# A change to a kernel

A Trainium2 kernel in Tile for eight cores. Each change is traced through the code before it is run; then its result is given, and at the end why.

## The inputs

From the reference program:

~~~python
kernel_name = 'mk_recurrent_d1_jaxref_r4_9e49bf'
~~~

The reference program's inputs, by name, type and shape, before any split over the cores:

~~~text
L0_attn_hidden_states: bfloat16 [4, 512, 512]
L0_attn_slope_rate: bfloat16 [16, 1, 1]
L0_attn_w_qkv: bfloat16 [6144, 512]
L0_attn_w_gate: bfloat16 [2048, 512]
L0_attn_w_out: bfloat16 [512, 2048]
L0_attn_norm_w: bfloat16 [2048]
L0_ffn_router_weight: bfloat16 [64, 512]
L0_ffn_router_bias: bfloat16 [64]
L0_ffn_expert_bias: bfloat16 [64, 512]
~~~

## The kernel

This version passes the check below.

~~~python
import concourse.bass as bass
import concourse.tile as tile
from concourse import mybir
from concourse.libnrt import (
    PhysicalAddress,
    get_dma_mask_from_physical,
    logical_to_physical_core_id,
)
from concourse.masks import make_identity
BF = mybir.dt.bfloat16
F32 = mybir.dt.float32
ACT = mybir.ActivationFunctionType
ALU = mybir.AluOpType
AX = mybir.AxisListType
POOL = mybir.EngineType.Pool
NH = 8
NT = 4
LN_EPS = 1e-5
RMS_EPS = 1e-6
def input_shard_spec():
    return {
        "L0_attn_hidden_states": (("core_a", "core_b"), None, None),
        "L0_attn_slope_rate": ("hbm", None, None),
        "L0_attn_w_qkv": ("hbm", None),
        "L0_attn_w_gate": ("hbm", None),
                "L0_attn_norm_w": ("hbm",),
            }
def _target(arm, rank):
    lg = arm.logical
    phys = logical_to_physical_core_id(
        lg - lg % 8 + rank, arm.node_id_4, trn_type="TRN2"
    )
    pa = PhysicalAddress.from_phys(phys)
    return pa, get_dma_mask_from_physical(arm.pa.phys, phys)
def kernel(tc, ins, outs):
    nc = tc.nc
    x = ins["L0_attn_hidden_states"]
    slope = ins["L0_attn_slope_rate"]
    wqkv = ins["L0_attn_w_qkv"]
    wgate = ins["L0_attn_w_gate"]
    wout = ins["L0_attn_w_out"]
    normw = ins["L0_attn_norm_w"]
    rw = ins["L0_ffn_router_weight"]
    rb = ins["L0_ffn_router_bias"]
    eb = ins["L0_ffn_expert_bias"]
    out = outs[0]
    with (
        tc.sbuf_pool(name="const", bufs=1) as cp,
        tc.sbuf_pool(name="work", bufs=2) as wp,
        tc.psum_pool(name="ps", bufs=1) as pp,
        tc.manual_schedule(),
    ):
        _body(tc, cp, wp, pp, x, slope, wqkv, wgate, wout, normw, rw, rb, eb, out)
def _body(tc, cp, wp, pp, x, slope, wqkv, wgate, wout, normw, rw, rb, eb, out):
    nc = tc.nc
    xt = cp.tile([128, NT, 512], BF, name="xt")
    slf = cp.tile([128, 8], F32, name="slf")
    nc.gpsimd.dma_start(
        out=slf[:], in_=slope.rearrange("h a b -> (a b) h").to_broadcast([128, 8])
    )
    for t in range(NT):
        eng = (nc.sync, nc.scalar)[t % 2]
        eng.dma_start(out=xt[:, t, :], in_=x[0, t * 128 : (t + 1) * 128, :])
    wq = cp.tile([128, NH, 4, 384], BF, name="wq")
    wg = cp.tile([128, 4, 1024], BF, name="wg")
    wo = cp.tile([128, 2 * NH, 512], BF, name="wo")
    rwt = cp.tile([128, 4, 64], BF, name="rwt")
    rwl = cp.tile([64, 512], BF, name="rwl")
    rbt = cp.tile([128, 64], BF, name="rbt")
    nw8 = cp.tile([8, 128], BF, name="nw8")
    ebt = cp.tile([128, 512], BF, name="ebt")
    def load_head(h):
        nc.sync.dma_start(
            out=wq[:, h, :, :], in_=wqkv[h * 384 : (h + 1) * 384, :], transpose=True
        )
    def load_g(g):
        nc.sync.dma_start(
            out=wg[:, :, g * 512 : (g + 1) * 512],
            in_=wgate[g * 512 : (g + 1) * 512, :],
            transpose=True,
        )
    for h in range(2):
        nc.sync.dma_start(
            out=wq[:, h, :, 256:384],
            in_=wqkv[h * 384 + 256 : h * 384 + 384, :],
            transpose=True,
        )
    for h in range(2):
        nc.sync.dma_start(
            out=wq[:, h, :, 0:256],
            in_=wqkv[h * 384 : h * 384 + 256, :],
            transpose=True,
        )
    load_g(0)
    load_head(2)
    load_head(3)
    load_head(4)
    load_head(5)
    load_g(1)
    load_head(6)
    load_head(7)
    hb = nc.sync.partition_id() & 1
    nc.sync.dma_start(
        out=wo[:, 0:8, :],
        in_=wout[:, bass.ds(nc.sync.snap(hb * 1024), 1024)],
        transpose=True,
    )
    nc.sync.dma_start(
        out=wo[:, 8:16, :],
        in_=wout[:, bass.ds(nc.sync.snap(1024 - hb * 1024), 1024)],
        transpose=True,
    )
    warm = cp.tile([128, 512], BF, name="warm")
    nc.vector.memset(warm[:], 0.0)
    ident = cp.tile([128, 128], BF, name="ident")
    make_identity(nc, ident[:])
    ones_col = cp.tile([128, 1], BF, name="ones_col")
    nc.vector.memset(ones_col[:], 1.0)
    row0 = cp.tile([128, 128], BF, name="row0")
    nc.vector.memset(row0[:], 0.0)
    nc.vector.memset(row0[0:1, :], 1.0)
    wb = cp.tile([128, 2, 128], BF, name="wb")
    nc.vector.memset(wb[:, :, 64:128], 0.0)
    nc.vector.memset(ebt[64:128, :], 0.0)
    mhalf = cp.tile([128, 4], F32, name="mhalf")
    nc.vector.memset(mhalf[:], -0.5)
    dist = cp.tile([128, 256], F32, name="dist")
    nc.gpsimd.iota(
        dist[:, 0:128],
        pattern=[[-1, 128]],
        base=0,
        channel_multiplier=1,
        allow_small_or_imprecise_dtypes=True,
    )
    nc.gpsimd.iota(
        dist[:, 128:256],
        pattern=[[-1, 128]],
        base=-1,
        channel_multiplier=0,
        allow_small_or_imprecise_dtypes=True,
    )
    kdd = cp.tile([128, 1], F32, name="kdd")
    nc.vector.tensor_copy(kdd[:], dist[:, 127:128])
    nc.vector.tensor_scalar_min(dist[:, 0:128], dist[:, 0:128], 0.0)
    primed = cp.tile([128, 1], F32, name="primed")
    nc.scalar.activation(primed[:], mhalf[:, 0:1], ACT.Exp)
    nc.gpsimd.dma_start(out=rwl[:], in_=rw[:, :])
    nc.gpsimd.dma_start(
        out=rbt[:], in_=rb.rearrange("(a e) -> a e", a=1).to_broadcast([128, 64])
    )
    nc.gpsimd.dma_start(out=nw8[:], in_=normw.rearrange("(h e) -> h e", e=128))
    ps_warm = pp.tile([128, 512], F32, name="ps_warm", tag="sc", bufs=3)
    for i in range(9):
        if i == 5:
            pid_pe = nc.tensor.snap(nc.tensor.partition_id() & 1)
            own_pe = nc.tensor.snap(pid_pe * 256)
        nc.tensor.matmul(
            ps_warm[:], lhsT=warm[:, 0:128], rhs=warm[:], start=True, stop=True
        )
    st = cp.tile([128, NT, 6], F32, name="st")
    mv = cp.tile([128, NT, 2], F32, name="mv")
    rstd = cp.tile([128, NT], F32, name="rstd")
    ve = cp.tile([128, NT], F32, name="ve")
    xn = cp.tile([128, NT, 512], BF, name="xn")
    xnt = cp.tile([128, 4, 512], BF, name="xnt")
    mk = cp.tile([128, NH, 256], BF, name="mk")
    l128 = cp.tile([128, 8], F32, name="l128")
    kdec = cp.tile([128, 8], F32, name="kdec")
    nwh = cp.tile([128, 8], F32, name="nwh")
    def stats(t):
        nc.vector.bn_stats(out=st[:, t, :], in_=xt[:, t, :])
    def aggr(t):
        nc.vector.bn_aggr(out=mv[:, t, :], in_=st[:, t, :])
    def root(t):
        nc.vector.tensor_scalar(
            ve[:, t : t + 1], mv[:, t, 1:2], LN_EPS, None, op0=ALU.add
        )
        nc.gpsimd.tensor_tensor(
            out=rstd[:, t : t + 1],
            in0=ve[:, t : t + 1],
            in1=mhalf[:, 0:1],
            op=ALU.pow,
        )
    def apply(t):
        nc.vector.tensor_scalar(
            xn[:, t, :],
            xt[:, t, :],
            mv[:, t, 0:1],
            rstd[:, t : t + 1],
            op0=ALU.subtract,
            op1=ALU.mult,
        )
    def trans(t):
        ps_x = pp.tile([128, 4, 128], BF, name="ps_x", tag="proj", bufs=3)
        for k in range(4):
            nc.tensor.transpose(
                ps_x[:, k, :], xn[:, t, k * 128 : (k + 1) * 128], ident[:]
            )
        return ps_x
    def evac(t, ps_x):
        if t == 2:
            nc.vector.tensor_copy(xnt[:, :, t * 128 : (t + 1) * 128], ps_x[:])
        else:
            nc.scalar.copy(xnt[:, :, t * 128 : (t + 1) * 128], ps_x[:])
    def mk_exp(h):
        nc.scalar.activation(
            mk[:, h, 0:256], dist[:], ACT.Exp, scale=slf[:, h : h + 1]
        )
    def mk_fix(h):
        nc.gpsimd.affine_select(
            out=mk[:, h, 0:128],
            in_=mk[:, h, 0:128],
            pattern=[[1, 128]],
            compare_op=ALU.is_ge,
            fill=0.0,
            base=0,
            channel_multiplier=-1,
        )
    vv = cp.tile([128, NT, NH, 128], BF, name="vv")
    qT = cp.tile([128, NH, 512], BF, name="qT")
    kT = cp.tile([128, NH, 512], BF, name="kT")
    gw = cp.tile([128, NH, 512], BF, name="gw")
    hT = cp.tile([128, 2, NH, 256], BF, name="hT")
    sq = cp.tile([128, NH, 512], BF, name="sq")
    def v_part(ps, p, u, i):
        t = 2 * u + i
        for k in range(4):
            nc.tensor.matmul(
                ps[:, i, :, :],
                lhsT=xnt[:, k, t * 128 : (t + 1) * 128],
                rhs=wq[:, 2 * p : 2 * p + 2, k, 256:384],
                start=(k == 0),
                stop=(k == 3),
            )
    def v_tile(tag="proj"):
        return pp.tile([128, 2, 2, 128], F32, name="ps_v", tag=tag, bufs=3)
    def v_mm(p, u):
        ps = v_tile()
        v_part(ps, p, u, 0)
        v_part(ps, p, u, 1)
        return ps
    def v_act(p, u, ps):
        nc.scalar.activation(
            vv[:, 2 * u : 2 * u + 2, 2 * p : 2 * p + 2, :], ps[:], ACT.Silu
        )
    def proj(w):
        ps = pp.tile([128, 512], F32, name="ps_p", tag="proj", bufs=3)
        for k in range(4):
            nc.tensor.matmul(
                ps[:], lhsT=w(k), rhs=xnt[:, k, :], start=(k == 0), stop=(k == 3)
            )
        return ps
    def qk(h):
        for o, dst in ((128, kT), (0, qT)):
            ps = proj(lambda k: wq[:, h, k, o : o + 128])
            nc.scalar.activation(dst[:, h, :], ps[:], ACT.Silu)
    def gate_mm(h):
        ps = proj(lambda k: wg[:, k, h * 128 : (h + 1) * 128])
        tg = wp.tile([128, 512], F32, name="tg")
        nc.scalar.activation(tg[:], ps[:], ACT.Tanh, scale=0.5)
        return tg
    def gate_w(h, tg):
        nc.vector.tensor_scalar(
            gw[:, h, :], tg[:], 1.0, nwh[:, h : h + 1], op0=ALU.add, op1=ALU.mult
        )
    def gate(h):
        gate_w(h, gate_mm(h))
    nc.scalar.activation(l128[:], slf[:], ACT.Exp, scale=-128.0)
    nc.scalar.activation(kdec[:], slf[:], ACT.Exp, scale=kdd[:])
    for h in range(7):
        mk_exp(h)
    stats(0)
    stats(1)
    aggr(0)
    stats(2)
    root(0)
    aggr(1)
    stats(3)
    root(1)
    aggr(2)
    aggr(3)
    root(2)
    root(3)
    ps_r = pp.tile([128, 4, 64], BF, name="ps_r", tag="misc")
    for k in range(4):
        nc.tensor.transpose(
            ps_r[:, k, :], rwl[:, k * 128 : (k + 1) * 128], ident[0:64, 0:64]
        )
    ps_n = pp.tile([128, 8], BF, name="ps_n", tag="sc", bufs=3)
    nc.tensor.transpose(ps_n[:], nw8[:], ident[0:8, 0:8])
    xs = []
    for t in range(NT):
        apply(t)
        xs.append(trans(t))
        if t != 2:
            evac(t, xs[t])
        if t == 1:
            v0 = v_tile("sc")
            v_part(v0, 0, 0, 0)
        if t == 2:
            v_part(v0, 0, 0, 1)
    evac(2, xs[2])
    v1 = v_tile("sc")
    v_part(v1, 0, 1, 0)
    v_part(v1, 0, 1, 1)
    nc.vector.tensor_copy(rwt[:], ps_r[:])
    nc.vector.tensor_scalar(nwh[:], ps_n[:], 0.5, None, op0=ALU.mult)
    pid_v = nc.vector.partition_id() & 1
    own_v = nc.vector.snap(pid_v * 2)
    for h in range(7, NH):
        mk_exp(h)
    for h in range(NH):
        mk_fix(h)
    nc.gpsimd.dma_start(out=ebt[0:64, :], in_=eb[:, :])
    ps_k0 = proj(lambda k: wq[:, 0, k, 128:256])
    ps_q0 = proj(lambda k: wq[:, 0, k, 0:128])
    v_act(0, 0, v0)
    nc.scalar.activation(kT[:, 0, :], ps_k0[:], ACT.Silu)
    nc.scalar.activation(qT[:, 0, :], ps_q0[:], ACT.Silu)
    ps_l = pp.tile([128, 2, 64], F32, name="ps_l", tag="misc")
    for t in range(2):
        for k in range(4):
            nc.tensor.matmul(
                ps_l[:, t, :],
                lhsT=xnt[:, k, bass.ds(own_pe + t * 128, 128)],
                rhs=rwt[:, k, :],
                start=(k == 0),
                stop=False,
            )
        nc.tensor.matmul(
            ps_l[:, t, :], lhsT=row0[:], rhs=rbt[:], start=False, stop=True
        )
    mx = cp.tile([128, 2], F32, name="mx")
    nc.vector.reduce_max(mx[:], ps_l[:], axis=AX.X)
    nc.vector.tensor_scalar(mx[:], mx[:], -0.5, None, op0=ALU.mult)
    th = cp.tile([128, 2, 64], F32, name="th")
    den = cp.tile([128, 2, 64], F32, name="den")
    ex = cp.tile([128, 2, 64], F32, name="ex")
    se = cp.tile([128, 2], F32, name="se")
    for t in range(2):
        nc.scalar.activation(
            th[:, t, :],
            ps_l[:, t, :],
            ACT.Tanh,
            bias=mx[:, t : t + 1],
            scale=0.5,
        )
    nc.vector.tensor_scalar(den[:], th[:], -1.0, 1.0, op0=ALU.mult, op1=ALU.add)
    nc.vector.reciprocal(den[:], den[:])
    nc.vector.scalar_tensor_tensor(
        ex[:], th[:], 1.0, den[:], op0=ALU.add, op1=ALU.mult
    )
    nc.vector.reduce_sum(se[:], ex[:], axis=AX.X)
    m8 = cp.tile([128, 2, 8], F32, name="m8")
    rest = cp.tile([128, 2, 64], F32, name="rest")
    for t in range(2):
        nc.vector.max(out=m8[:, t, :], in_=ex[:, t, :])
        nc.vector.match_replace(
            out=rest[:, t, :],
            in_to_replace=m8[:, t, :],
            in_values=ex[:, t, :],
            imm_value=0.0,
        )
    rs = cp.tile([128, 2], F32, name="rs")
    nc.vector.reciprocal(rs[:], se[:])
    sw = cp.tile([128, 2], F32, name="sw")
    nc.vector.reduce_sum(sw[:], m8[:], axis=AX.X)
    nc.vector.tensor_mul(sw[:], sw[:], rs[:])
    nc.vector.tensor_sub(rest[:], ex[:], rest[:])
    for t in range(2):
        nc.vector.tensor_scalar(
            wb[:, t, 0:64], rest[:, t, :], rs[:, t : t + 1], None, op0=ALU.mult
        )
    wbt = cp.tile([128, 2, 128], BF, name="wbt")
    gg = cp.tile([128, 2, 512], BF, name="gg")
    def router_tr():
        ps_w = pp.tile([128, 2, 128], BF, name="ps_w", tag="misc")
        for t in range(2):
            nc.tensor.transpose(ps_w[:, t, :], wb[:, t, :], ident[:])
        nc.vector.tensor_copy(wbt[:], ps_w[:])
    def router_out(t):
        ps_f = pp.tile([128, 512], F32, name="ps_f", tag="misc")
        nc.tensor.matmul(
            ps_f[:], lhsT=wbt[:, t, :], rhs=ebt[:], start=True, stop=True
        )
        fp = wp.tile([128, 512], F32, name="fp")
        nc.vector.scalar_tensor_tensor(
            fp[:],
            xn[:, bass.ds(own_v + t, 1), :].rearrange("p a f -> p (a f)"),
            sw[:, t : t + 1],
            ps_f[:],
            op0=ALU.mult,
            op1=ALU.add,
        )
        return fp
    def router_silu(t, fp):
        nc.scalar.activation(gg[:, t, :], fp[:], ACT.Silu)
    def ktr(h):
        ps = pp.tile([128, 3, 128], BF, name="ps_k", tag="sc", bufs=3)
        for j in range(3):
            nc.tensor.transpose(
                ps[:, j, :], kT[:, h, j * 128 : (j + 1) * 128], ident[:]
            )
        kd = wp.tile([128, 3, 128], BF, name="kd")
        nc.scalar.activation(kd[:], ps[:], ACT.Copy, scale=kdec[:, h : h + 1])
        return kd
    def scores(h):
        qd = wp.tile([128, 3, 128], BF, name="qd")
        nc.vector.tensor_tensor(
            out=qd[:],
            in0=qT[:, h, 128:512].rearrange("p (a f) -> p a f", a=3),
            in1=mk[:, h : h + 1, 128:256].to_broadcast([128, 3, 128]),
            op=ALU.mult,
        )
        ps = pp.tile([128, 4, 128], F32, name="ps_a", tag="sc", bufs=3)
        for j in range(4):
            nc.tensor.matmul(
                ps[:, j, :],
                lhsT=kT[:, h, j * 128 : (j + 1) * 128],
                rhs=qT[:, h, j * 128 : (j + 1) * 128],
                start=True,
                stop=True,
            )
        pt = wp.tile([128, 4, 128], BF, name="pt")
        nc.vector.tensor_tensor(
            out=pt[:],
            in0=ps[:],
            in1=mk[:, h : h + 1, 0:128].to_broadcast([128, 4, 128]),
            op=ALU.mult,
        )
        return pt, qd
    def states(h, kd):
        ps = pp.tile([128, 3, 128], F32, name="ps_kv", tag="sc", bufs=3)
        for j in range(3):
            nc.tensor.matmul(
                ps[:, j, :], lhsT=kd[:, j, :], rhs=vv[:, j, h, :], start=True, stop=True
            )
        kv = wp.tile([128, 3, 128], BF, name="kv")
        nc.vector.tensor_copy(kv[:, 0, :], ps[:, 0, :])
        for j in (1, 2):
            nc.vector.scalar_tensor_tensor(
                kv[:, j, :],
                kv[:, j - 1, :],
                l128[:, h : h + 1],
                ps[:, j, :],
                op0=ALU.mult,
                op1=ALU.add,
            )
        return kv
    def mix(ps, h, blocks, pq, kv):
        pt, qd = pq
        c = blocks[0]
        for j in blocks:
            nc.tensor.matmul(
                ps[:, (j - c) * 128 : (j - c + 1) * 128],
                lhsT=vv[:, j, h, :],
                rhs=pt[:, j, :],
                start=(j == c),
                stop=(j == 0),
                skip_group_check=True,
            )
        for j in blocks:
            if j > 0:
                nc.tensor.matmul(
                    ps[:, (j - c) * 128 : (j - c + 1) * 128],
                    lhsT=kv[:, j - 1, :],
                    rhs=qd[:, j - 1, :],
                    start=False,
                    stop=True,
                    skip_group_check=True,
                )
    ps_ss = pp.tile([128, 8], F32, name="ps_ss", tag="ss")
    def av(h):
        ps = pp.tile([128, 512], F32, name="ps_o", tag="proj", bufs=3)
        mix(ps, h, range(4), pts[h], kvs[h])
        nc.vector.tensor_tensor(
            out=hT[:, :, h, :],
            in0=ps[:].rearrange("p (a f) -> p a f", a=2),
            in1=gw[:, h, :].rearrange("p (a f) -> p a f", a=2),
            op=ALU.mult,
        )
        nc.scalar.activation(sq[:, h, :], ps[:], ACT.Square)
    sqa = cp.tile([128, 512], F32, name="sqa")
    sqb = cp.tile([128, 512], BF, name="sqb")
    def add_sq(h):
        nc.gpsimd.tensor_tensor(
            out=sqb[:] if h == 6 else sqa[:],
            in0=sq[:, 0, :] if h == 1 else sqa[:],
            in1=sq[:, h, :],
            op=ALU.add,
        )
    def sums(src, first, last):
        for t in range(NT):
            nc.tensor.matmul(
                ps_ss[:, t : t + 1],
                lhsT=src[:, t * 128 : (t + 1) * 128],
                rhs=ones_col[:],
                start=(first and t == 0),
                stop=last,
                skip_group_check=True,
            )
    hx = cp.tile([128, NH, 256], BF, name="hx")
    ssr = cp.tile([128, NT], F32, name="ssr")
    ssb = cp.tile([128, NT], F32, name="ssb")
    PIECES = ((0, 0, 256), (0, 256, 512), (1, 0, 256), (1, 256, 384), (1, 384, 512))
    STORES = ((0, 0, 256), (0, 256, 512), (1, 0, 256), (1, 256, 512))
    stores = [cp.tile([128, 8, 256], BF, name=f"gath{i}") for i in range(4)]
    gath = stores[:3] + [stores[3][:, :, 0:128], stores[3][:, :, 128:256]]
    is0 = nc.sync.partition_id() == 0
    RG = [list(range(8))]
    pts = {}
    kvs = {}
    fps = {}
    for h in range(4):
        if h > 0:
            qk(h)
            kd = ktr(h)
            av(h - 1)
            pts[h] = scores(h)
        if h in fps:
            router_silu(h - 1, fps[h])
        if h == 0:
            v_act(0, 1, v1)
        gate(h)
        if h == 0:
            kd = ktr(h)
            pts[h] = scores(h)
            router_tr()
        if h < 2:
            fps[h + 1] = router_out(h)
        if h == 0:
            v_act(1, 0, v_mm(1, 0))
        else:
            v_act(1 + h // 2, h % 2, v_mm(1 + h // 2, h % 2))
        kvs[h] = states(h, kd)
        if h > 1:
            add_sq(h - 1)
    probe = cp.tile([1, 8], BF, name="probe")
    nc.gpsimd.tensor_copy(probe[:], hT[0:1, 0, 2, 0:8])
    with tc.collective(
        replica_groups=RG,
        shared_outs=[hx[:], ssr[:]] + [g_[:] for g_ in stores],
        sems=8,
    ) as cc:
        def send(dst, src, sem):
            for arm in tc.SwitchCoreId([POOL], n=256):
                rank = arm.logical % 8
                pa, mask = _target(arm, rank ^ 1)
                cc.remote_dma(
                    dst,
                    src(rank),
                    remote_sem=cc.sems[sem],
                    pid=pa.pnc,
                    routing_id=pa.rid,
                    dma_engine_mask=mask,
                )
        def send_heads(lo, hi, sem):
            send(hx[:, lo:hi, :], lambda rank: hT[:, 1 - rank % 2, lo:hi, :], sem)
        def send_ss():
            send(ssr[:], lambda rank: ssb[:], 2)
        ys = {}
        def oproj(i, heads, src, first=False, last=False):
            t, f0, f1 = PIECES[i]
            ps = ys[i][:, 0 : f1 - f0]
            for n, h in enumerate(heads):
                if src == "own":
                    lhsT = hT[
                        :, bass.ds(pid_pe, 1), h, t * 128 : (t + 1) * 128
                    ].rearrange("p a f -> p (a f)")
                    w = wo[:, h, f0:f1]
                else:
                    lhsT = hx[:, h, t * 128 : (t + 1) * 128]
                    w = wo[:, 8 + h, f0:f1]
                nc.tensor.matmul(
                    ps,
                    lhsT=lhsT,
                    rhs=w,
                    start=(first and n == 0),
                    stop=(last and n == len(heads) - 1),
                    skip_group_check=True,
                )
        for h in range(4, 8):
            qk(h)
            kd = ktr(h)
            av(h - 1)
            pts[h] = scores(h)
            if h == 4:
                send_heads(0, 2, 0)
                send_heads(2, 4, 0)
            if h == 6:
                send_heads(4, 6, 0)
            if h == 7:
                send_heads(6, 7, 1)
            tg = gate_mm(h)
            if h < 6:
                gate_w(h, tg)
            add_sq(h - 1)
            if h < 6:
                v_act(3, h % 2, v_mm(3, h % 2))
            kvs[h] = states(h, kd)
            if h >= 6:
                gate_w(h, tg)
        ys[0] = pp.tile([128, 512], F32, name="ps_y0", tag="misc")
        for i in (1, 2):
            ys[i] = pp.tile([128, 512], F32, name=f"ps_y{i}", tag="sc", bufs=3)
        cc.wait_inc(cc.sems[0], 48, acquire=[hx[:, 0:6, :]])
        oproj(0, range(6), "prt", first=True)
        halves = [
            pp.tile([128, 512], F32, name=f"ps_h{a}", tag="proj", bufs=3)
            for a in range(2)
        ]
        for a in range(2):
            mix(halves[a], 7, (2 * a, 2 * a + 1), pts[7], kvs[7])
        def last_h(a):
            nc.vector.tensor_tensor(
                out=hT[:, a, 7, :],
                in0=halves[a][:, 0:256],
                in1=gw[:, 7, 256 * a : 256 * a + 256],
                op=ALU.mult,
            )
        def last_sq(a):
            nc.scalar.activation(
                sq[:, 7, 256 * a : 256 * a + 256], halves[a][:, 0:256], ACT.Square
            )
        last_h(0)
        last_sq(1)
        last_sq(0)
        last_h(1)
        send_heads(7, 8, 1)
        oproj(1, range(6), "prt", first=True)
        sums(sqb, True, False)
        sums(sq[:, 7, :], False, True)
        nc.vector.tensor_copy(ssb[:], ps_ss[:, 0:NT])
        send_ss()
        oproj(0, range(8), "own")
        cc.wait_inc(cc.sems[1], 32, acquire=[hx[:, 6:8, :]])
        cc.wait_inc(cc.sems[2], 16, acquire=[ssr[:]])
        tot = cp.tile([128, 2], F32, name="tot")
        rr = cp.tile([128, 2], F32, name="rr")
        own2 = bass.ds(own_v, 2)
        nc.vector.tensor_add(tot[:], ssb[:, own2], ssr[:, own2])
        nc.vector.tensor_scalar(
            tot[:], tot[:], 1.0 / 2048, RMS_EPS, op0=ALU.mult, op1=ALU.add
        )
        nc.gpsimd.tensor_tensor(
            out=rr[:], in0=tot[:], in1=mhalf[:, 0:2], op=ALU.pow
        )
        oproj(0, (6, 7), "prt", last=True)
        oproj(1, range(8), "own")
        oproj(1, (6, 7), "prt", last=True)
        for i in (3, 4):
            ys[i] = pp.tile([128, 512], F32, name=f"ps_y{i}", tag="proj", bufs=3)
        for i in (2, 3, 4):
            oproj(i, range(8), "own", first=True)
            oproj(i, range(8), "prt", last=True)
        for i, (t, f0, f1) in enumerate(PIECES):
            t1 = wp.tile([128, f1 - f0], BF, name=f"t1{f1 - f0}")
            nc.vector.scalar_tensor_tensor(
                t1[:],
                ys[i][:, 0 : f1 - f0],
                rr[:, t : t + 1],
                gg[:, t, f0:f1],
                op0=ALU.mult,
                op1=ALU.mult,
            )
            nc.vector.tensor_tensor(
                out=gath[i][:, 0, :],
                in0=t1[:],
                in1=xt[:, bass.ds(own_v + t, 1), f0:f1].rearrange("p a f -> p (a f)"),
                op=ALU.add,
            )
        for arm in tc.SwitchCoreId([POOL], n=256):
            rank = arm.logical % 8
            pa, mask = _target(arm, 0)
            for i in range(len(PIECES)):
                if rank == 0:
                    cc.wait_inc(cc.sems[3 + i], 80, acquire=[gath[i][:, 1:8, :]])
                else:
                    cc.remote_dma(
                        gath[i][:, rank, :],
                        gath[i][:, 0, :],
                        remote_sem=cc.sems[3 + i],
                        pid=pa.pnc,
                        routing_id=pa.rid,
                        dma_engine_mask=mask,
                    )
        ov = out.rearrange("b (h t p) f -> t p (b h) f", h=2, t=2)
        for i, (t, f0, f1) in enumerate(STORES):
            nc.sync.dma_start(out=ov[t, :, :, f0:f1], in_=stores[i][:], cond=is0)
~~~

## The check

Each version is built for the chip and then run in the instruction-level simulator with its race detector on. The run must end, and the outputs must be finite and agree with the reference within bounds. A version can fail by a data race, a semaphore race, a deadlock, NaN or inf, wrong values, a read of memory that it has not written, or a refusal by the build. The simulator fills memory that was never written with NaN and refuses most reads of bytes that still belong to an earlier tile. Tile gives a tile its slot at its first write; tiles of one tag take their slots in the order in which the code first writes them, while other ready work may be reordered; a deadlock over slots is found when the kernel is built.

## Change 1, to the kernel above

~~~diff
--- before.py
+++ after.py
@@ -59,7 +59,7 @@
         out=slf[:], in_=slope.rearrange("h a b -> (a b) h").to_broadcast([128, 8])
     )
     for t in range(NT):
-        eng = (nc.sync, nc.scalar)[t % 2]
+        eng = nc.sync if t == 0 else nc.scalar
         eng.dma_start(out=xt[:, t, :], in_=x[0, t * 128 : (t + 1) * 128, :])
     wq = cp.tile([128, NH, 4, 384], BF, name="wq")
     wg = cp.tile([128, 4, 1024], BF, name="wg")
@@ -281,19 +281,20 @@
     aggr(3)
     root(2)
     root(3)
-    ps_r = pp.tile([128, 4, 64], BF, name="ps_r", tag="misc")
-    for k in range(4):
-        nc.tensor.transpose(
-            ps_r[:, k, :], rwl[:, k * 128 : (k + 1) * 128], ident[0:64, 0:64]
-        )
-    ps_n = pp.tile([128, 8], BF, name="ps_n", tag="sc", bufs=3)
-    nc.tensor.transpose(ps_n[:], nw8[:], ident[0:8, 0:8])
     xs = []
     for t in range(NT):
         apply(t)
         xs.append(trans(t))
         if t != 2:
             evac(t, xs[t])
+        if t == 0:
+            ps_r = pp.tile([128, 4, 64], BF, name="ps_r", tag="misc")
+            for k in range(4):
+                nc.tensor.transpose(
+                    ps_r[:, k, :], rwl[:, k * 128 : (k + 1) * 128], ident[0:64, 0:64]
+                )
+            ps_n = pp.tile([128, 8], BF, name="ps_n", tag="sc", bufs=3)
+            nc.tensor.transpose(ps_n[:], nw8[:], ident[0:8, 0:8])
         if t == 1:
             v0 = v_tile("sc")
             v_part(v0, 0, 0, 0)
@@ -337,42 +338,44 @@
     den = cp.tile([128, 2, 64], F32, name="den")
     ex = cp.tile([128, 2, 64], F32, name="ex")
     se = cp.tile([128, 2], F32, name="se")
-    for t in range(2):
-        nc.scalar.activation(
-            th[:, t, :],
-            ps_l[:, t, :],
-            ACT.Tanh,
-            bias=mx[:, t : t + 1],
-            scale=0.5,
-        )
-    nc.vector.tensor_scalar(den[:], th[:], -1.0, 1.0, op0=ALU.mult, op1=ALU.add)
-    nc.vector.reciprocal(den[:], den[:])
-    nc.vector.scalar_tensor_tensor(
-        ex[:], th[:], 1.0, den[:], op0=ALU.add, op1=ALU.mult
-    )
-    nc.vector.reduce_sum(se[:], ex[:], axis=AX.X)
+    rs = cp.tile([128, 2], F32, name="rs")
+    sw = cp.tile([128, 2], F32, name="sw")
     m8 = cp.tile([128, 2, 8], F32, name="m8")
     rest = cp.tile([128, 2, 64], F32, name="rest")
-    for t in range(2):
-        nc.vector.max(out=m8[:, t, :], in_=ex[:, t, :])
-        nc.vector.match_replace(
-            out=rest[:, t, :],
-            in_to_replace=m8[:, t, :],
-            in_values=ex[:, t, :],
-            imm_value=0.0,
-        )
-    rs = cp.tile([128, 2], F32, name="rs")
-    nc.vector.reciprocal(rs[:], se[:])
-    sw = cp.tile([128, 2], F32, name="sw")
-    nc.vector.reduce_sum(sw[:], m8[:], axis=AX.X)
-    nc.vector.tensor_mul(sw[:], sw[:], rs[:])
-    nc.vector.tensor_sub(rest[:], ex[:], rest[:])
-    for t in range(2):
-        nc.vector.tensor_scalar(
-            wb[:, t, 0:64], rest[:, t, :], rs[:, t : t + 1], None, op0=ALU.mult
-        )
     wbt = cp.tile([128, 2, 128], BF, name="wbt")
     gg = cp.tile([128, 2, 512], BF, name="gg")
+    def router_tanh():
+        for t in range(2):
+            nc.scalar.activation(
+                th[:, t, :],
+                ps_l[:, t, :],
+                ACT.Tanh,
+                bias=mx[:, t : t + 1],
+                scale=0.5,
+            )
+        nc.gpsimd.tensor_scalar(
+            den[:], th[:], -1.0, 1.0, op0=ALU.mult, op1=ALU.add
+        )
+        nc.gpsimd.tensor_scalar(th[:], th[:], 1.0, None, op0=ALU.add)
+        nc.gpsimd.tensor_tensor(out=ex[:], in0=th[:], in1=den[:], op=ALU.divide)
+    def router_topk():
+        nc.vector.reduce_sum(se[:], ex[:], axis=AX.X)
+        for t in range(2):
+            nc.vector.max(out=m8[:, t, :], in_=ex[:, t, :])
+            nc.vector.match_replace(
+                out=rest[:, t, :],
+                in_to_replace=m8[:, t, :],
+                in_values=ex[:, t, :],
+                imm_value=0.0,
+            )
+        nc.vector.reciprocal(rs[:], se[:])
+        nc.vector.reduce_sum(sw[:], m8[:], axis=AX.X)
+        nc.vector.tensor_mul(sw[:], sw[:], rs[:])
+        nc.vector.tensor_sub(rest[:], ex[:], rest[:])
+        for t in range(2):
+            nc.vector.tensor_scalar(
+                wb[:, t, 0:64], rest[:, t, :], rs[:, t : t + 1], None, op0=ALU.mult
+            )
     def router_tr():
         ps_w = pp.tile([128, 2, 128], BF, name="ps_w", tag="misc")
         for t in range(2):
@@ -516,22 +519,25 @@
             qk(h)
             kd = ktr(h)
             av(h - 1)
-            pts[h] = scores(h)
-        if h in fps:
-            router_silu(h - 1, fps[h])
         if h == 0:
             v_act(0, 1, v1)
-        gate(h)
+        if h == 2:
+            router_tr()
+        if h == 3:
+            router_silu(0, fps[0])
+        tg = gate_mm(h)
         if h == 0:
             kd = ktr(h)
-            pts[h] = scores(h)
-            router_tr()
-        if h < 2:
-            fps[h + 1] = router_out(h)
+        pts[h] = scores(h)
+        gate_w(h, tg)
         if h == 0:
-            v_act(1, 0, v_mm(1, 0))
-        else:
-            v_act(1 + h // 2, h % 2, v_mm(1 + h // 2, h % 2))
+            router_tanh()
+        if h == 1:
+            router_topk()
+        if h >= 2:
+            fps[h - 2] = router_out(h - 2)
+        p, u = (1, 0) if h == 0 else (1 + h // 2, h % 2)
+        v_act(p, u, v_mm(p, u))
         kvs[h] = states(h, kd)
         if h > 1:
             add_sq(h - 1)
@@ -580,10 +586,18 @@
                     skip_group_check=True,
                 )
         for h in range(4, 8):
+            if h == 7:
+                ys[0] = pp.tile([128, 512], F32, name="ps_y0", tag="misc")
             qk(h)
             kd = ktr(h)
             av(h - 1)
-            pts[h] = scores(h)
+            if h == 4:
+                router_silu(1, fps[1])
+            if h == 7:
+                cc.wait_inc(cc.sems[0], 48, acquire=[hx[:, 0:6, :]])
+                oproj(0, range(2), "prt", first=True)
+            if h >= 6:
+                pts[h] = scores(h)
             if h == 4:
                 send_heads(0, 2, 0)
                 send_heads(2, 4, 0)
@@ -593,6 +607,7 @@
                 send_heads(6, 7, 1)
             tg = gate_mm(h)
             if h < 6:
+                pts[h] = scores(h)
                 gate_w(h, tg)
             add_sq(h - 1)
             if h < 6:
@@ -600,11 +615,9 @@
             kvs[h] = states(h, kd)
             if h >= 6:
                 gate_w(h, tg)
-        ys[0] = pp.tile([128, 512], F32, name="ps_y0", tag="misc")
         for i in (1, 2):
             ys[i] = pp.tile([128, 512], F32, name=f"ps_y{i}", tag="sc", bufs=3)
-        cc.wait_inc(cc.sems[0], 48, acquire=[hx[:, 0:6, :]])
-        oproj(0, range(6), "prt", first=True)
+        oproj(0, range(2, 6), "prt")
         halves = [
             pp.tile([128, 512], F32, name=f"ps_h{a}", tag="proj", bufs=3)
             for a in range(2)
@@ -628,11 +641,12 @@
         last_h(1)
         send_heads(7, 8, 1)
         oproj(1, range(6), "prt", first=True)
+        oproj(0, range(3), "own")
         sums(sqb, True, False)
         sums(sq[:, 7, :], False, True)
         nc.vector.tensor_copy(ssb[:], ps_ss[:, 0:NT])
         send_ss()
-        oproj(0, range(8), "own")
+        oproj(0, range(3, 8), "own")
         cc.wait_inc(cc.sems[1], 32, acquire=[hx[:, 6:8, :]])
         cc.wait_inc(cc.sems[2], 16, acquire=[ssr[:]])
         tot = cp.tile([128, 2], F32, name="tot")
~~~

### Trace

1. The diff, in order.
 - `xt` loads: t=0 on `nc.sync`, t=1..3 on `nc.scalar`.
 - `ps_r` (tag `misc`) and `ps_n` (tag `sc`): now written after `trans(0)` and `evac(0)`.
 - Router: tanh and top-k become `router_tanh` and `router_topk`. `den`, `th+1` and a divide run on `nc.gpsimd`; `rs`, `sw`, `m8`, `rest` are declared earlier.
 - Loop h=0..3: `scores` after `gate_mm`, router pieces spread over h=0..3, `fps` keyed 0 and 1.
 - Loop h=4..7: `router_silu(1, ...)` at h=4. At h=7, `ys[0]`, the `sems[0]` wait and `oproj(0, range(2), ...)` are pulled in.
 - Tail: `oproj(0, ...)` split into 2:6 "prt", 0:3 "own" and 3:8 "own".

2. Loads. With t=1,2,3 on the scalar queue, does any reader rely on queue order? `stats(t)` reads `xt[:, t, :]`, and Tile puts a completion wait on that dependency. The four destinations are disjoint. The crossbar transposes remain on `nc.sync` alone, and the moved loads are plain, so no second transposing stream appears.

3. PSUM total. `proj` 3, `sc` 3, `misc` 1 and `ss` 1 make 8 banks, unchanged by the diff.
 - First writes of `sc`: `ps_warm`, `ps_n`, `v0`, `v1`. `v1` takes the bank of `ps_warm`, whose matmuls are over.
 - The next `sc` tile is `ps_k` of head 0, which needs `ps_n` freed; `nc.vector.tensor_scalar(nwh[:], ps_n[:], ...)` stands before the loop.
 - `ps_a` of head 0 needs `v0` freed, by `v_act(0, 0, v0)` before the loop. `ps_kv` needs `v1` freed, by `v_act(0, 1, v1)`, which precedes head 0's `ktr`.
 No wait in this chain points forward.

4. `misc`, one bank: `ps_r`, `ps_l`, `ps_w`, `ps_f`, `ps_f`, `ps_y0`. `ps_r` is freed by `tensor_copy(rwt[:], ps_r[:])` before `ps_l`. `ps_l` is now held until `router_tanh` at h=0. Could a `misc` write on the tensor queue precede that? The next is `router_tr` at h=2, two trips later. `ps_w` is freed by the `wbt` copy, and each `ps_f` by the `fp` instruction. `ps_y0` has its `tile()` call at h=7 and its first write in `oproj(0, range(2), ...)`, after the last `ps_f` at h=3. The order is consistent.

5. Router arithmetic. `mx` is -0.5 times the row maximum, so `th = tanh(0.5*(l-max))` is at most 0 and `den = 1-th` lies in [1, 2]. Then `th` becomes 1+th and `ex = (1+th)/(1-th) = exp(l-max)`, the earlier formula without a separate reciprocal. Is `th` overwritten before `den` reads it? Both are `nc.gpsimd` instructions over the same partitions, and Tile tracks the write-after-read. No divisor is zero.

6. Legality. Operands of the three new Pool instructions are fp32 SBUF tiles `[128, 2, 64]`; none is PSUM, which the Trainium skill forbids to GpSimd. ACT, not Pool, reads `ps_l`. The Trainium skill does not say whether `ALU.divide` exists on this engine; `ALU.pow` already runs there through the same call. This remains a small open build risk.

7. Loop h=0..3, per engine.
 - h=0: ACT does `v_act(0,1)`, gate tanh, `kd`, then two router tanh. Their bias `mx` is from Vector before the loop. Pool follows with `ex`.
 - h=1: Vector does av(0), `qd`, `pt`, `gate_w`, then `router_topk`, which writes `rs`, `sw`, `rest` and `wb[:, t, 0:64]`. It waits on Pool work whose own inputs are already ahead.
 - h=2: tensor does qk(2), `ktr`, mix for head 1, then `router_tr`, which reads `wb` from h=1. `router_out(0)` comes after the `wbt` copy. `fps[0]` is set here.
 - h=3: `router_silu(0, fps[0])` reads a tile written at h=2; `router_out(1)` sets `fps[1]`.
 - h=4: `router_silu(1, fps[1])`.
 `fp` has two slots for two tiles. `wb[:, :, 64:128]` and `ebt[64:128]` are zeroed earlier. Every key exists before its use.

8. Does moving `scores` starve `av` or `states`? `av(h-1)` reads `pts[h-1]`, `kvs[h-1]` and `gw[:, h-1]`, all from the preceding trip. The `pt` and `qd` writes of trip h come after `av(h-1)`, in two-slot rings. The V pairs: (p,u) is (1,0), (1,1), (2,0), (2,1), then (3,0), (3,1), as before; `states(6)` finds pair 3 complete.
 The `proj` ring in a middle trip is k, q, o, g, v. The g tile needs k freed by its Silu, v needs q's Silu, and the next k needs o's multiply and Square. All precede in queue order.

9. The early remote wait at h=7. Increments of `sems[0]`: `send_heads(0,2,0)` and `(2,4,0)` at h=4 and `(4,6,0)` at h=6, 16 each, 48 in total, matching `wait_inc(cc.sems[0], 48, ...)`. Could two partners block each other? Each sends the third message at h=6, after `av(5)`, before reaching this wait. That send reads local `hT` only and comes before this wait, so neither core's third send waits for `sems[0]`, whichever queue carries the wait. `send_heads(6, 7, 1)` stands after the wait, but its receiver waits on `sems[1]` for 32 much later. No increment other than the three can meet the 48.

10. Accumulation in `ys[0]`. Order: prt 0,1 with `start` on head 0; prt 2..5; own 0..2; own 3..7; prt 6,7 with `stop` on head 7. Sixteen products, each once. Between them other groups use `start`: `ps_a`, the gate's `ps_p`, `ps_kv`, halves, `ys[1]` and `ps_ss`. A starting matmul clears bits only within its own 2 KiB bank, as the Trainium skill's PSUM page states, and `ps_y0` owns the sole `misc` bank. The partial sum survives.

11. Reads of those matmuls. `hx` heads 0..1 and 2..5 lie in the acquired `hx[:, 0:6, :]`. Own heads 0..2 of `hT` were written by `av`; own 3..7 includes head 7, written by `last_h(0)` and `last_h(1)` earlier in program order. The `pid_pe` slice may make a conservative wait cover both halves, but those writers need only `halves` and `gw`, so no cycle arises.

12. Tail slots. `ys[1]` and `ys[2]` take `sc` banks after `ps_kv` of head 7; with `ps_kv` released by its Vector reads, three slots suffice. `halves`, then `ys[3]` and `ys[4]`, use `proj` as before. `tg` has two slots; at h=6 and 7 `gate_w` still reads its own trip's tile.

13. Weighing. The riskiest new access is the early read of `hx` at h=7, closed by the three sends that total 48 and precede the wait on every core. The long `ps_l` hold is closed by `router_tr` moving to h=2. What remains is whether the builder takes the Pool divide. The forecast is a pass.

Verdict before the run: it passes the check (chance of passing: 84 in 100).

### Result

The version was refused by the build.

~~~text
AssertionError: tensor_tensor on nc.gpsimd: divide with in0 dt.float32, in1 dt.float32 and out dt.float32 has no Pool-engine datapath: with a floating-point out the Pool engine runs only pow, or add, subtract and mult on floating-point inputs (neuron-cc: NCC_IBIR766 "the Pool engine only supports pow/add/subtract/mult for float TensorTensor", or NCC_IXCG966 / NCC_IXCG083 when in0 is a 32- or 64-bit integer); use nc.vector.tensor_tensor
~~~

## Trying a fix

The message refuses `divide` in a Pool `tensor_tensor` with `in0`, `in1` and `out` all float32. The change adds such a call in `router_tanh`: `ex`, `th` and `den` are F32 tiles. Steps 6 and 13 left this open as a risk. The other Pool `tensor_tensor` calls use `pow` or `add`, which the message allows. The two Pool `tensor_scalar` calls just before it were already accepted when this line stopped the build. A repair has to form (1+th)/(1-th) from supported instructions. Reciprocal and multiply on Vector were used for this quotient before the change. At the head of `router_topk` they stand directly before the first reader of `ex` and keep the new split across h=0 and h=1.

~~~diff
--- before.py
+++ after.py
@@ -358,6 +358,7 @@
         )
         nc.gpsimd.tensor_scalar(th[:], th[:], 1.0, None, op0=ALU.add)
-        nc.gpsimd.tensor_tensor(out=ex[:], in0=th[:], in1=den[:], op=ALU.divide)
     def router_topk():
+        nc.vector.reciprocal(den[:], den[:])
+        nc.vector.tensor_mul(ex[:], th[:], den[:])
         nc.vector.reduce_sum(se[:], ex[:], axis=AX.X)
         for t in range(2):
~~~

The refused call is gone, and both replacements are forms that the passing kernel builds on Vector. `den` lies in [1, 2], so the reciprocal is finite, and `th` already holds 1+th. Vector waits at h=1 on Pool work from h=0, whose inputs are ahead of it, so no cycle appears and no tile is added. What the build stop may have hidden is a fault in the moved `ys[0]` work at h=7 or the rings; their recounted order looks sound. Chance of passing: 87 in 100.

The patched version passed the check.

The pass confirms the cause: with the Pool `divide` gone, the build accepts the rest of the change, the two Pool `tensor_scalar` calls included, and the outputs stay within bounds. It does not show the result on a chip, where the patched version was not run. The patch cures the fault. It gives up forming the quotient on Pool and returns two instructions to Vector. No other printed Pool call uses `divide`.

## Why change 1 failed

The rule that decides the case comes from the message alone: a `tensor_tensor` with a floating-point out has a Pool datapath for only four operators. The builder asserts on operator and dtypes, so no schedule, wait or value matters. Before change 1 these lines were protected because Vector formed the quotient.

On a chip. The build refuses this version, so no program exists and nothing reaches a chip.

The trace in hindsight. Step 6 went wrong. It reached the right line, then leaned on "`ALU.pow` already runs there through the same call". That inferred one operator from another on the same engine. The printed code gave weaker support than assumed: every Pool `tensor_tensor` in the passing kernel uses `ALU.pow` or `ALU.add`, and no line had run `divide` on Pool. Step 13 kept it as what remains, but ranked the `hx` read above it, and its forecast of a pass was wrong.

Step 9 also misdescribes `cc.wait_inc`. As called here, without `block_collective=True`, it executes nothing and no queue carries it, so no send stands "after the wait" in a blocking sense. This core's later reads and writes of the acquired `hx[:, 0:6, :]` wait, the first of them those of `oproj(0, range(2), "prt", first=True)`. The count of three sends at 16, giving 48, is correct, and the patched version keeps these lines. Step 7's "Pool follows with `ex`" describes an instruction that the build refuses.

To carry over. When a change moves elementwise arithmetic to `nc.gpsimd`, check each ALU operator with its dtypes, not only the memory of the operands: per the message, a float-output `tensor_tensor` there allows only pow, or add, subtract and mult on floating-point inputs.
